# A change to a kernel

A Trainium2 kernel in raw Bass. Each change is traced through the code before it is run; then its result is given, and at the end why.

## The inputs

From the reference program:

~~~python
kernel_name = 'mk_cond_seq_d2_seqx_r4_3ef755'
~~~

The reference program's inputs, by name, type and shape:

~~~text
x: float32 [16, 256, 256]
itok_B_6_14: int32 [16]
itok_B_34_63: int32 [16]
fside_Bx16xSxS_0: float32 [16, 16, 256, 256]
mask_Bx1xSxS_bk0: bool [16, 1, 256, 256]
L0_cond_ln_g: float32 [256]
L0_cond_ln_b: float32 [256]
L0_cond_subj_emb: float32 [32, 64]
L0_cond_hyp_w1: float32 [64, 128]
L0_cond_hyp_b1: float32 [128]
L0_cond_hyp_w2: float32 [128, 128]
L0_cond_hyp_b2: float32 [128]
L0_cond_sty_w1: float32 [128, 64]
L0_cond_sty_b1: float32 [64]
L0_cond_sty_w2: float32 [64, 512]
L0_cond_sty_b2: float32 [512]
L0_cond_router_w: float32 [256, 8]
L0_cond_exp_w1: float32 [8, 256, 1024]
L0_cond_exp_b1: float32 [8, 1024]
L0_cond_exp_w2: float32 [8, 1024, 256]
L0_cond_exp_b2: float32 [8, 256]
L1_cond_W_ada: float32 [256, 512]
L1_cond_b_ada: float32 [512]
L1_cond_Wq: float32 [256, 256]
L1_cond_bq: float32 [256]
L1_cond_Wk: float32 [256, 256]
L1_cond_bk: float32 [256]
L1_cond_Wv: float32 [256, 256]
L1_cond_bv: float32 [256]
L1_cond_Wo: float32 [256, 256]
L1_cond_bo: float32 [256]
L1_cond_W1: float32 [256, 1024]
L1_cond_b1: float32 [1024]
L1_cond_W2: float32 [1024, 256]
L1_cond_b2: float32 [256]
L1_cond_g2: float32 [256]
L1_cond_beta2: float32 [256]
~~~

## The kernel

This version passes the check below. Parts that the changes do not touch are left out, as marked.

~~~python
from contextlib import ExitStack
import numpy as np
import concourse.bass as bass
from concourse import mybir
F32 = mybir.dt.float32
F32R = mybir.dt.float32r
I32 = mybir.dt.int32
U32 = mybir.dt.uint32
U8 = mybir.dt.uint8
ALU = mybir.AluOpType
ACT = mybir.ActivationFunctionType
X = mybir.AxisListType.X
P = 128
B, T, D = 16, 256, 256
J = T // P
C = D // P
E, FF = 8, 1024
F = FF // P
# ... lines 19 to 26 stand in the diff
LN_G, LN_B, HYP_B1, HYP_B2, STY_B1, STY_B2 = 0, 2, 4, 5, 6, 7
ADA_B, Q_B, K_B, FF_B1, LN2_G, LN2_B = 11, 15, 17, 19, 27, 29
FREQ, VECS = 31, 32
IDENT, BELOW, ONES, SLOT, TILE_NO, REGION_ROW, SPREAD, CONSTS = 0, 128, 256, 384, 392, 464, 472, 728
class Steps:
    def __init__(self, eng, sem, base=0):
        self.eng, self.sem, self.at = eng, sem, base
# ... lines 34 to 36 left out
    def then(self, instruction):
        self.did(instruction)
        self.eng.wait_ge(self.sem, self.at)
    def then_alone(self, instruction):
        self.did(instruction)
        wait_alone(self.eng, self.sem, self.at)
def wait_alone(eng, sem, value):
    if isinstance(value, int):
        eng.wait_ge(sem, value)
    else:
        value = eng.to_reg(value)
        eng.wait_ge(sem, 1)
        eng.wait_ge(sem, value)
def wait_free(eng, sem, value, alone=False):
    if isinstance(value, int):
        if value > 0:
            eng.wait_ge(sem, value)
    elif alone:
        wait_alone(eng, sem, value)
    else:
        eng.wait_ge(sem, value)
# ... lines 58 to 70 left out
def spread(ap, shape, at):
    return ap.unsqueeze(at).to_broadcast(shape)
def condition_and_route(nc, ctx, io, keep):
    sems = {}
    def sem(name):
        if name not in sems:
            sems[name] = ctx.enter_context(nc.semaphore(name))
        return sems[name]
    def sb(name, shape, dt=F32):
        return ctx.enter_context(nc.sbuf_tensor(name, shape, dt))
    def bank(name):
        return ctx.enter_context(nc.psum_tensor(name, [P, 512], F32))
    const, vec = keep["const"], keep["vec"]
    ident = const[:, IDENT:IDENT + P]
# ... lines 85 to 89 left out
    w1 = sb("w1", [P, E, C * FF])
    w2 = sb("w2", [P, E, F * D])
    router = sb("router", [P, C, E])
    zeros = sb("zeros", [P, D])
    xin = [sb(f"xin{i}", [P, J, D]) for i in range(2)]
# ... lines 95 to 106 left out
    columns = sb("columns", [P, 2, C * T])
    hT, h2T = [columns[:, i, :].rearrange("p (c t) -> p c t", c=C) for i in range(2)]
    token_rows = sb("token_rows", [P, 2, J * D])
    h2 = [token_rows[:, i, :].rearrange("p (j d) -> p j d", j=J) for i in range(2)]
# ... lines 111 to 124 left out
    row_i = [sb(f"row_i{i}", [P, K * J], U32) for i in range(2)]
    chosen_all = sb("chosen_all", [P, B, K * J])
    row_all = sb("row_all", [P, B, K * J])
    tiles_n = sb("tiles_n", [P, E])
    tiles_cum = [sb(f"tiles_cum{i}", [P, E]) for i in range(2)]
    delta = sb("delta", [P, E])
    pad_row = sb("pad_row", [1, E], I32)
    tile_e = sb("tile_e", [1, TILES])
# ... lines 133 to 164 stand in the diff
        sp.dma_start(const[:], io["const"]).then_inc(consts_in, 16)
        sp.dma_start(vec[:], io["vec"]).then_inc(consts_in, 16)
        for i in range(2):
# ... lines 168 to 179 stand in the diff
                sp.dma_start(xin[par][:], x_rows[bass.ds(2 * i + par, 1)].rearrange("b p j d -> p (b j) d")
                             ).then_inc(sem(f"x_in{par}"), 16)
# ... lines 182 to 189 stand in the diff
        sp.wait_ge(sem("tables_ready"), 1)
        def expert_of(t):
# ... lines 192 to 222 stand in the diff
        pool.memset(zeros[:], 0.0).then_inc(sem("zeros_set"), 1)
        pool.wait_ge(sem("half_set"), 1)
        pool.wait_ge(sem("ids_in"), 16)
        pool.indirect_dma_start(cond["emb"][0:B, :], None, io["subj_emb"],
                                bass.IndirectOffsetOnAxis(ap=cond["ids"][:, 0:1], axis=0),
                                bounds_check=SUBJ - 1, oob_is_err=False).then_inc(sem("emb_in"), 16)
# ... lines 229 to 236 left out
        def send_rows(b, par, k):
            for j in range(J):
                q = k * J + j
                pool.indirect_dma_start(dispatch, bass.IndirectOffsetOnAxis(ap=row_i[par][:, q:q + 1], axis=0),
                                        h2[par][:, j, :], None,
                                        bounds_check=E * REGION - 1, oob_is_err=False).then_inc(sem(f"row_sent{par}"), 16)
        def step(i, par, rows, cols, routed):
# ... lines 244 to 251 left out
            if cols:
# ... lines 253 to 256 left out
        pool.wait_ge(sem("row_i_ready"), B)
        pool.wait_ge(sem("h2_ready"), B)
# ... lines 259 to 271 stand in the diff
        cond_scalar(nc, act, cond, vec, sem)
        def load_experts(b):
            for dst, src in ((w1, io["w1"]), (w2, io["w2"])):
                dst, src = [ap.rearrange("p e (i n) -> p (e i) n", i=2)[:, bass.ds(b, 1), :] for ap in (dst[:], src)]
# ... lines 276 to 281 stand in the diff
                act.wait_ge(sem("gap_ready"), b - 1)
                act.activation(gap_exp[:], gap[:], ACT.Exp).then_inc(sem("gap_exp_ready"), 1)
            if rows:
                act.wait_ge(sem("xnT_done"), b + 1)
                if not (isinstance(b, int) and b == 0):
# ... lines 287 to 290 left out
            if cols:
                p = 1 - par
                own = i if par else i - 1
                act.wait_ge(sem("back_done"), b)
                if not (isinstance(own, int) and own == 0):
                    act.wait_ge(sem(f"row_sent{p}"), 16 * K * J * own)
                act.activation(h2[p], ps_back[:, :].rearrange("p (j d) -> p j d", j=J), ACT.Copy).then_inc(sem("h2_ready"), 1)
# ... lines 298 to 329 stand in the diff
    @block.tensor
    def _(pe):
        pe.wait_ge(consts_in, consts_need)
        cond_tensor(nc, pe, cond, ident, ps_h0, ps_h1, sem)
        pe.wait_ge(sem("router_in"), 16)
        def step(i, par, rows, cols, routed):
# ... lines 336 to 349 left out
            if cols:
# ... lines 351 to 363 left out
                last.then_inc(sem("back_done"), 1)
        xin_n = keep["xn"]
        pipeline(pe, step)
        def turn_in(tile):
            t = tile.t
            pe.wait_ge(sem(f"tile_in{tile.par}"), 16 * (tile.before + 1))
            if isinstance(t, int) and t == 0:
                pe.wait_ge(sem("h2_ready"), B)
                pe.wait_ge(sem("hT_ready"), C * B)
# ... lines 373 to 411 stand in the diff
                turn_in(tile.ahead(1))
            if a_tile(t - 1):
# ... lines 414 to 416 left out
    def _(dve):
        xn = keep["xn"]
        dve.wait_ge(consts_in, consts_need)
        cond_vector(nc, dve, cond, vec, ps_h0, ps_h1, gamma, beta, keep, sem)
# ... lines 421 to 423 left out
        def step(i, par, rows, cols, routed):
# ... lines 425 to 432 left out
            if rows:
                dve.bn_stats(row_stats[:, 1, :], xin[par][:, 1, :]).then_inc(sem("row_stats_done"), 1)
            if rows:
                wait_free(dve, sem("row_rstd_ready"), b, alone=True)
# ... lines 437 to 448 left out
            if routed:
                dve.wait_ge(sem("logits_done"), b - 1)
                dve.tensor_copy(logits[:], ps_logit[:, 0:n].rearrange("p (j e) -> p j e", j=J)).then_inc(sem("logits_taken"), 1)
# ... lines 452 to 464 left out
            if routed:
# ... lines 466 to 469 left out
                dve.tensor_tensor(gap[:], best[:, :, 1], best[:, :, 0], ALU.subtract).then_inc(sem("gap_ready"), 1)
            if rows:
                dve.wait_ge(sem("row_rstd_ready"), b + 1)
                wait_free(dve, sem("xnT_done"), b)
                dve.tensor_scalar(xn[:, 0, :], xin[par][:, 0, :], row_mv[:, 0, 0:1], row_rstd[:, 0:1],
                                  ALU.subtract, ALU.mult).then_inc(sem("xn_ready"), 1)
# ... lines 476 to 478 left out
            if rows:
                dve.tensor_scalar(xn[:, 1, :], xin[par][:, 1, :], row_mv[:, 1, 0:1], row_rstd[:, 1:2],
                                  ALU.subtract, ALU.mult).then_inc(sem("xn_ready"), 1)
# ... lines 482 to 501 left out
            if routed:
                dve.wait_ge(sem("route_step"), summed)
                first = gates[:, bass.ds(b - 2, 1), 0, :].rearrange("p b j -> p (b j)")
# ... lines 505 to 508 left out
                dve.tensor_tensor(count[:], ps_rank[:, n + E:n + 2 * E], count_mid[:], ALU.add).then_inc(sem("count_ready"), 1)
# ... lines 510 to 512 left out
            if routed:
# ... lines 514 to 516 left out
                dve.tensor_copy(first, gap_sum[:]).then_inc(sem("gates_ready"), 1)
# ... lines 518 to 523 left out
            if cols:
                dve.wait_ge(sem("col_step"), scale.at)
                wait_free(dve, sem("back_done"), b - 1)
# ... lines 527 to 529 left out
            if routed:
                dve.wait_ge(sem("route_step"), route.at)
                wait_free(dve, sem(f"row_sent{par}"), 16 * K * J * (i - 1))
                dve.tensor_copy(row_i[par][:], row_f[:]).then_inc(sem("row_i_ready"), 1)
                route.did(dve.tensor_copy(row_all[:, bass.ds(b - 2, 1), :].rearrange("p b q -> p (b q)"), row_f[:]))
        pipeline(dve, step)
# ... lines 536 to 543 stand in the diff
        for shift in (1, 2, 4):
            s.did(dve.tensor_copy(tiles_cum[1 - now][:, 0:shift], tiles_cum[now][:, 0:shift]))
            s.then(dve.tensor_tensor(tiles_cum[1 - now][:, shift:E], tiles_cum[now][:, shift:E], tiles_cum[now][:, 0:E - shift], ALU.add))
# ... lines 547 to 555 stand in the diff
        s.then(dve.tensor_tensor(tiles, spread(tile_e[:], [1, TILES, E], 2), spread(slot8[0:1, :], [1, TILES, E], 1), ALU.is_equal))
# ... lines 557 to 563 stand in the diff
        dve.wait_ge(sem("h2T_ready"), B)
        every = chosen_all[:].rearrange("p b q -> p (b q)")
        s.then(dve.tensor_tensor(big, spread(every, [P, B * K * J, E], 2), spread(slot8, [P, B * K * J, E], 1), ALU.is_equal))
        s.then(dve.tensor_tensor(big, big, spread(delta[:], [P, B * K * J, E], 1), ALU.mult))
        s.then(dve.tensor_reduce(every, big, X, ALU.add))
        s.then(dve.tensor_tensor(every, every, row_all[:].rearrange("p b q -> p (b q)"), ALU.add))
# ... lines 570 to 626 stand in the diff
        self.t = UNROLL * round_ + offset
        self.par = offset % 2
        self.before = UNROLL // 2 * round_ + offset // 2
    def ahead(self, n):
        return Tile(self.round, self.offset + n)
def a_tile(t):
    return not isinstance(t, int) or 0 <= t < TILES
# ... lines 634 to 642 left out
def pipeline(eng, step):
# ... lines 644 to 647 left out
    with eng.Fori(2, B // 2) as i:
        step(i, 0, True, True, True)
# ... lines 650 to 661 stand in the diff
        "t_int": sb("t_int", [P, B], I32), "t": sb("t", [P, B]), "q": sb("q", [P, B]), "qh": sb("qh", [P, B]),
        "ql": sb("ql", [P, B]), "r": sb("r", [P, B]), "angle": sb("angle", [P, 2, B]), "turns": sb("turns", [P, 2, B]),
        "wave": sb("wave", [P, 2, B]), "half": sb("half", [P, 2, B]),
    }
def cond_tensor(nc, pe, w, ident, ps_a, ps_b, sem):
    pe.wait_ge(sem("emb_in"), 16)
# ... lines 668 to 678 stand in the diff
    last.then_inc(sem("cond_product"), 1)
    pe.wait_ge(sem("wave_ready"), 1)
    for m in range(2 * C):
        for c in range(C):
            last = pe.matmul(ps_b[:, m * B:(m + 1) * B], w["ada_w"][:, c, m * P:(m + 1) * P], w["wave"][:, c, :],
                             start=(c == 0), stop=(c == C - 1))
    last.then_inc(sem("cond_product"), 1)
def cond_scalar(nc, act, w, vec, sem):
# ... lines 687 to 691 left out
    act.activation(w["log"][:], w["exp"][:], ACT.Ln, bias=1.0).then_inc(sem("soft_log_ready"), 1)
    act.wait_ge(sem("sine_ready"), 1)
    act.activation(w["half"][:], w["turns"][:], ACT.Tanh, scale=0.5).then_inc(sem("tanh_ready"), 1)
def cond_vector(nc, dve, w, vec, ps_a, ps_b, gamma, beta, keep, sem):
    s = Steps(dve, sem("cond_step"))
    dve.wait_ge(sem("cond_in"), 16 * 6)
# ... lines 698 to 708 left out
        last = dve.tensor_scalar(w["angle"][:, i, :], w["q"][:], vec[:, FREQ:FREQ + 1], None, ALU.mult)
    s.then(last)
    for i in range(2):
        last = dve.tensor_scalar(w["turns"][:, i, :], w["angle"][:, i, :], 1.0 / (2 * np.pi), 0.25 * i, ALU.mult, ALU.add)
# ... lines 713 to 719 left out
    dve.wait_ge(sem("cond_product"), 1)
    dve.tensor_copy(w["embT"][:], ps_a[0:SE, 0:B]).then_inc(sem("cond_layer"), 1)
    dve.wait_ge(sem("cond_product"), 2)
    dve.tensor_scalar(w["a1"][:], ps_b[0:SH, 0:B], vec[:, HYP_B1:HYP_B1 + 1], 0.0, ALU.add, ALU.max).then_inc(sem("cond_layer"), 1)
    dve.wait_ge(sem("cond_product"), 3)
    dve.tensor_scalar(w["a2"][:], ps_a[0:SH, 0:B], vec[:, HYP_B2:HYP_B2 + 1], None, ALU.add).then_inc(sem("cond_layer"), 1)
    dve.wait_ge(sem("cond_product"), 4)
    dve.tensor_scalar(w["a3"][:], ps_b[0:SH // 2, 0:B], vec[0:SH // 2, STY_B1:STY_B1 + 1], 0.0, ALU.add, ALU.max).then_inc(sem("cond_layer"), 1)
    dve.wait_ge(sem("cond_product"), 5)
    for c in range(C):
        dve.tensor_scalar(w["pre"][:, c, :], ps_a[:, c * B:(c + 1) * B], vec[:, STY_B2 + c:STY_B2 + c + 1], None, ALU.add)
        last = dve.tensor_scalar(beta[:, c, :], ps_a[:, (C + c) * B:(C + c + 1) * B], vec[:, STY_B2 + C + c:STY_B2 + C + c + 1], None, ALU.add)
# ... lines 732 to 740 left out
    dve.wait_ge(sem("cond_product"), 6)
    for c in range(C):
        dve.tensor_scalar(keep["scale"][:, c, :], ps_b[:, c * B:(c + 1) * B], vec[:, ADA_B + c:ADA_B + c + 1], 1.0, ALU.add, ALU.add)
        last = dve.tensor_scalar(keep["shift"][:, c, :], ps_b[:, (C + c) * B:(C + c + 1) * B],
                                 vec[:, ADA_B + C + c:ADA_B + C + c + 1], None, ALU.add)
    s.then(last)
CHUNK = 2
PIECES = H // CHUNK
RING = PIECES // 2
# ... lines 750 to 752 left out
GROUP = 4
# ... lines 754 to 761 left out
def transformer(nc, ctx, io, keep):
    sems = {}
    def sem(name):
        if name not in sems:
            sems[name] = ctx.enter_context(nc.semaphore(name))
        return sems[name]
    def sb(name, shape, dt=F32):
        return ctx.enter_context(nc.sbuf_tensor(name, shape, dt))
    def bank(name):
        return ctx.enter_context(nc.psum_tensor(name, [P, 512], F32))
    const, vec, gates, out_row = keep["const"], keep["vec"], keep["gates"], keep["out_row"]
    scale, shift, xn = keep["scale"], keep["shift"], keep["xn"]
    ident = const[:, IDENT:IDENT + P]
# ... lines 775 to 779 left out
    w1 = {n: sb(f"ff1_{n}", [P, C, FF], F32R) for n in ("hi", "lo")}
    w2 = {n: sb(f"ff2_{n}", [P, F, D], F32R) for n in ("hi", "lo")}
    bv, bo, b2 = [sb(n, [P, D]) for n in ("bv", "bo", "b2")]
# ... lines 783 to 800 left out
    bias = sb("bias", [P, RING, CHUNK, J * T])
# ... lines 802 to 812 left out
    hT_part = {n: sb(f"hT_{n}", [P, C, T], F32R) for n in ("hi", "lo")}
    tanh_f = sb("tanh_f", [P, 4, T])
    up_f = sb("up_f", [P, 4, T])
    act_part = {n: sb(f"act_{n}", [P, F, T], F32R) for n in ("hi", "lo")}
# ... lines 817 to 823 left out
    b1_row = probT[:, 0:2, :, :].rearrange("p h j t -> p (h j t)")
# ... lines 825 to 833 left out
    def _(sp):
# ... lines 835 to 837 left out
        def load_mask(n):
            wait_free(sp, sem("mask_taken"), n, alone=True)
            sp.dma_start(mask[:], mask_rows[bass.ds(n, 1)].rearrange("b p j k -> p (b j) k")).then_inc(sem("mask_in"), 16)
        def load_bias(n, c):
            wait_free(sp, sem("p_turned"), H * n + CHUNK * (c - RING + 1), alone=True)
# ... lines 843 to 845 left out
        def keep_rows(n, par):
            sp.wait_ge(sem("xmT_ready"), C * (n + 1))
            wait_free(sp, sem("wo_done"), n - 1, alone=True)
            sp.dma_start(xmT_kept[par][:], xmT[:]).then_inc(sem("xm_kept"), 16)
        def send_parts(n):
            wait_free(sp, sem("stack_in"), 16 * 16 * n, alone=True)
# ... lines 852 to 869 left out
        def step(n, par):
# ... lines 871 to 878 left out
            if exists(n - 2):
                sp.wait_ge(sem("result_ready"), n - 1)
                sp.dma_start(out_rows[bass.ds(n - 2, 1)].rearrange("b p j d -> p (b j) d"), result[:]).then_inc(sem("out_sent"), 16)
# ... lines 882 to 898 left out
    def _(pool):
# ... lines 900 to 904 left out
        def gather(n):
            wait_free(pool, sem("src_read"), n)
            wait_free(pool, sem("xmT_ready"), C * n)
            pool.tensor_copy(gate_now[:], gates[:, bass.ds(n, 1), :, :].rearrange("p b k j -> p (b k j)")).then_inc(sem("entry_cols"), 1)
            pool.tensor_copy(mod_now[:, 0, :], scale[:, :, bass.ds(n, 1)].rearrange("p c b -> p (c b)")).then_inc(sem("entry_cols"), 1)
            pool.tensor_copy(mod_now[:, 1, :], shift[:, :, bass.ds(n, 1)].rearrange("p c b -> p (c b)")).then_inc(sem("entry_cols"), 1)
            pool.tensor_copy(row_now[:], out_row[:, bass.ds(n, 1), :].rearrange("p b q -> p (b q)")).then_inc(sem("entry_cols"), 1)
            wait_alone(pool, sem("entry_cols"), 4 * (n + 1))
# ... lines 913 to 919 stand in the diff
            pool.tensor_tensor(act_part["lo"][:, 2 * pair:2 * pair + 2, :], up_f[:, at:at + 2, :],
                               act_part["hi"][:, 2 * pair:2 * pair + 2, :].bitcast(F32), ALU.subtract).then_inc(sem("act_split"), 1)
# ... lines 922 to 926 left out
        def prepare_sum(n):
            pool.wait_ge(sem("x3_ready"), n + 1)
            wait_free(pool, sem("out_sent"), 16 * n)
            pool.tensor_tensor(x3b[:], x3[:], spread(b2[:], [P, J, D], 1), ALU.add).then_inc(sem("x3b_ready"), 1)
# ... lines 931 to 945 left out
    def _(act):
        for dst, name in ((wq, "wq"), (wk, "wk"), (wv, "wv")):
            act.dma_start(dst[:], io[name]).then_inc(sem("qkv_in"), 16)
        act.dma_start(bv[:], io["rows"][0].partition_broadcast(P)).then_inc(sem("qkv_in"), 16)
        act.wait_ge(sem("rows_in"), 16 * K * J)
        for i, dst in enumerate((bo, b2)):
            act.dma_start(dst[:], io["rows"][1 + i].partition_broadcast(P)).then_inc(sem("layer_in"), 16)
# ... lines 953 to 955 left out
        act.dma_start(b1_row, io["ff_b1"].partition_broadcast(P)).then_inc(sem("layer_in"), 16)
        for i, dst in enumerate(w2_raw):
            act.dma_start(dst, io["ff_w2"][:, 2 * i:2 * i + 2, :].rearrange("p f d -> p (f d)")).then_inc(sem("layer_in"), 16)
        def exponentials(n, h, par):
            act.wait_ge(sem("neg_ready"), J * (H * n + h + 1))
            for j in range(J):
                act.activation(head_rows(h, j), head_rows(h, j), ACT.Exp, scale=-1.0,
                               bias=neg_max[par][:, h, j:j + 1], accum_out=total[par][:, h, j:j + 1]).then_inc(sem("p_ready"), 1)
        def take_probT(n, h):
            act.wait_ge(sem("p_turned"), H * n + h + 1)
            wait_free(act, sem("pv_done"), GROUPS * n + h // GROUP - 1)
            act.activation(probT[:, h % (2 * GROUP), :, :], halves(ps_p[h % 2][:, :]), ACT.Copy).then_inc(sem("pT_scalar"), 1)
# ... lines 968 to 975 left out
        def upper(n, which, bank, shift_by):
            act.wait_ge(sem(f"{which}_done"), n + 1)
            wait_free(act, sem("split_sent"), 64 * n)
            for m in range(C):
                act.activation(part[f"{which}_hi"][:, m, :], bank[:, m * T:(m + 1) * T], ACT.Identity,
                               bias=shift_by[:, m:m + 1]).then_inc(sem(f"{which}_split"), 1)
        def take_ctx(n, g):
            act.wait_ge(sem("pv_done"), GROUPS * n + (g + 1) * (GROUPS // 2))
            wait_free(act, sem("wo_done"), n)
            act.activation(ctxT[:, g, :], ps_ctx[:, g * T:(g + 1) * T], ACT.Copy).then_inc(sem("ctx_taken"), 1)
        def take_hT(n):
            act.wait_ge(sem("h_turned"), n + 1)
            wait_free(act, sem("ff1_done"), 4 * n)
            act.activation(hT_part["hi"][:], halves(ps_k[:, :]), ACT.Identity, bias=1.0).then_inc(sem("hT_upper"), 1)
# ... lines 990 to 998 left out
            act.activation(act_part["hi"][:, 2 * pair:2 * pair + 2, :], up_f[:, at:at + 2, :], ACT.Copy).then_inc(sem("act_upper"), 1)
        def step(n, par):
            for h in range(H):
                ahead, head = neighbour(n, h, 1)
# ... lines 1003 to 1030 left out
    def _(pe):
# ... lines 1032 to 1042 left out
        def turn_probs(n, h):
            pe.wait_ge(sem("p_ready"), J * (H * n + h + 1))
            before, head = neighbour(n, h, -2)
# ... lines 1046 to 1157 left out
        def step(n, par):
            for h in range(H):
                ahead, head = neighbour(n, h, 2)
# ... lines 1161 to 1193 left out
                if h % GROUP == 1:
                    before, head = neighbour(n, h, -GROUP - 1)
# ... lines 1196 to 1199 left out
    def _(dve):
# ... lines 1201 to 1205 left out
            dve.wait_ge(sem("rows_in"), 16 * K * J * (n + 1))
# ... lines 1207 to 1296 left out
            dve.scalar_tensor_tensor(hT_part["lo"][:], halves(ps_k[:, :]), 1.0, hT_part["hi"][:].bitcast(F32),
                                     ALU.add, ALU.subtract).then_inc(sem("hT_split"), 1)
# ... lines 1299 to 1333 left out
                dve.tensor_copy(w1["hi"][:, c, :], w1_raw[c]).then_inc(sem("w_upper"), 1)
            for i in range(4):
                dve.tensor_scalar(w2["hi"][:, 2 * i:2 * i + 2, :].rearrange("p f d -> p (f d)"), w2_raw[i], 0.5, None,
                                  ALU.mult).then_inc(sem("w_upper"), 1)
            dve.wait_ge(sem("w_upper"), C + 4)
            for c in range(C):
                dve.tensor_tensor(w1["lo"][:, c, :], w1_raw[c], w1["hi"][:, c, :].bitcast(F32), ALU.subtract)
            for i in range(4):
                last = dve.scalar_tensor_tensor(w2["lo"][:, 2 * i:2 * i + 2, :].rearrange("p f d -> p (f d)"), w2_raw[i], 0.5,
                                                w2["hi"][:, 2 * i:2 * i + 2, :].rearrange("p f d -> p (f d)").bitcast(F32),
                                                ALU.mult, ALU.subtract)
            last.then_inc(sem("setup_done"), 1)
        def step(n, par):
            if isinstance(n, int) and n == -1:
                prepare_attention()
            for h in range(H):
                ahead, head = neighbour(n, h, 1)
# ... lines 1351 to 1401 left out
def layers(nc, io):
    with ExitStack() as ctx:
        keep = {
            "const": ctx.enter_context(nc.sbuf_tensor("const", [P, CONSTS], F32)),
            "vec": ctx.enter_context(nc.sbuf_tensor("vec", [P, VECS], F32)),
            "gates": ctx.enter_context(nc.sbuf_tensor("gates", [P, B, K, J], F32)),
            "out_row": ctx.enter_context(nc.sbuf_tensor("out_row", [P, B, K * J], U32)),
            "scale": ctx.enter_context(nc.sbuf_tensor("scale", [P, C, B], F32)),
            "shift": ctx.enter_context(nc.sbuf_tensor("shift", [P, C, B], F32)),
            "xn": ctx.enter_context(nc.sbuf_tensor("xn", [P, J, D], F32)),
# ... lines 1412 to 1418 stand in the diff
            condition_and_route(nc, first, io, keep)
        with ExitStack() as second:
            transformer(nc, second, io, keep)
def kernel(**inputs):
# ... lines 1423 to 1425 left out
    def first(name):
        return given["L0_cond_" + name]
    def second(name):
        return given["L1_cond_" + name]
    def columns(v):
# ... lines 1431 to 1446 left out
    arrays = {
        "x": given["x"].reshape(B * T, D),
        "subject": given["itok_B_6_14"].reshape(B, 1).view(np.uint32),
        "timestep": given["itok_B_34_63"],
        "bias": given["fside_Bx16xSxS_0"],
        "mask": given["mask_Bx1xSxS_bk0"].reshape(B, T, T).view(np.uint32),
        "vec": vec, "const": const,
        "subj_emb": first("subj_emb"), "hyp_w1": first("hyp_w1"), "hyp_w2": first("hyp_w2"),
        "sty_w1": first("sty_w1"), "sty_w2": first("sty_w2"),
# ... lines 1456 to 1462 stand in the diff
        "rows": np.stack([second("bv"), second("bo"), second("b2")]),
    }
    arrays = {k: np.ascontiguousarray(v) for k, v in arrays.items()}
    nc = bacc.Bacc("TRN2", target_bir_lowering=False, num_devices=1)
    io = {k: nc.dram_tensor(k + "_dram", v.shape, mybir.dt.from_np(v.dtype), kind="ExternalInput").ap() for k, v in arrays.items()}
    io["out"] = nc.dram_tensor("out_dram", (B * T, D), F32, kind="ExternalOutput").ap()
# ... lines 1469 to 1471 left out
~~~

## The check

Each version is built for the chip and then run in the instruction-level simulator with its race detector on. The run must end, and the outputs must be finite and agree with the reference within bounds. A version can fail by a data race, a semaphore race, a deadlock, NaN or inf, wrong values, a read of memory that it has not written, or a refusal by the build. The simulator fills memory that was never written with NaN and refuses most reads of bytes that still belong to an earlier tile.

## Change 1, to the kernel above

~~~diff
--- before.py
+++ after.py
@@ -19,8 +19,9 @@
 K = 2
 H, HD = 16, 16
 SUBJ, SE, SH = 32, 64, 128
-REGION = B * T + P
-TILES = (K * B * T - P) // P + E
+TOK = 256
+REGION = B * T + TOK
+TILES = (K * B * T - TOK) // TOK + E
 MAGIC = 8388608.0
 MASKED = -2.0 ** 127
 LARGEST = 3.0e38
@@ -133,32 +134,36 @@
     tile_ok = sb("tile_ok", [1, TILES])
     tile_row = sb("tile_row", [1, TILES])
     tile_tab = sb("tile_tab", [1, 2, TILES], I32)
-    htok = [xin[0][:, i, :] for i in range(2)]
-    y = xin[1][:, 0, :]
-    hid = token_rows[:].rearrange("p i n -> p (i n)")
-    htokT = {n: sb(f"htokT_{n}", [P, C, P], F32R) for n in ("hi", "lo")}
-    hidT = {n: sb(f"hidT_{n}", [P, FF], F32R) for n in ("hi", "lo")}
+    htok = [buf[:] for buf in xin]
+    y = h2
+    hid = columns[:].rearrange("p i n -> p (i n)").rearrange("p (s m) -> p s m", s=HID_SLOTS)
+    htokT = {n: sb(f"htokT_{n}", [P, C, TOK], F32R) for n in ("hi", "lo")}
+    hidT = {n: sb(f"hidT_{n}", [P, F, TOK], F32R) for n in ("hi", "lo")}
     w1_part = {n: sb(f"w1_{n}", [P, PARTS, 512], F32R) for n in ("hi", "lo")}
     w2_part = {n: sb(f"w2_{n}", [P, PARTS, 512], F32R) for n in ("hi", "lo")}
-    b1 = [sb(f"b1_row{i}", [P, FF]) for i in range(2)]
+    b1 = sb("b1_columns", [P, E, F])
     b2 = [sb(f"b2_row{i}", [P, D]) for i in range(2)]
     big = columns[:, 0, :].rearrange("p (q e) -> p q e", e=E)
-    tiles = b1[1][0:1, 0:TILES * E].rearrange("p (t e) -> p t e", e=E)
-    ada_w = b1[0][:].rearrange("p (c n) -> p c n", c=C)
-    sty_w2 = b1[1][0:SH // 2, 0:2 * D]
-    ps_t, ps_h0, ps_h1, ps_th0, ps_th1, ps_y = [bank(n) for n in ("ps_t", "ps_h0", "ps_h1", "ps_th0", "ps_th1", "ps_y")]
-    ps_logit, ps_rank, ps_back = ps_th0, ps_th1, ps_y
-    ps_h, ps_th = [ps_h0, ps_h1], [ps_th0, ps_th1]
+    tiles = columns[0:1, 1, 0:TILES * E].rearrange("p (t e) -> p t e", e=E)
+    ps_t = bank("ps_t")
+    ps_h = [bank(f"ps_h{i}") for i in range(F // 2)]
+    ps_y = [bank(f"ps_y{j}") for j in range(J)]
+    ps_h0, ps_h1, ps_logit, ps_rank = ps_h
+    ps_back = ps_y[0]
     x_rows = io["x"].rearrange("(b j p) d -> b p j d", j=J, p=P)
     dispatch, expert_out = io["dispatch"], io["expert_out"]
     consts_in = keep["consts_in"]
     consts_need = 16 * 2
-    cond = cond_weights(nc, sb, ada_w, sty_w2)
+    cond = cond_weights(nc, sb, w1[:, E - 1, :])
     def w1_piece(e, k):
         start = (k % C) * FF + (k // C) * 512
         return w1[:, bass.ds(e, 1), start:start + 512].rearrange("p e n -> p (e n)")
     def w2_piece(e, k):
         return w2[:, bass.ds(e, 1), k * 512:(k + 1) * 512].rearrange("p e n -> p (e n)")
+    def lower_pair(eng, t, g):
+        rows = slice(2 * g, 2 * g + 2)
+        slots = slice(2 * g % HID_SLOTS, 2 * g % HID_SLOTS + 2)
+        return eng.tensor_tensor(hidT["lo"][:, rows, :], hid[:, slots, :], hidT["hi"][:, rows, :].bitcast(F32), ALU.subtract)
     block = ctx.enter_context(nc.Block())
     @block.sync
     def _(sp):
@@ -168,12 +173,13 @@
             sp.dma_start(xin[i][:], x_rows[i]).then_inc(sem(f"x_in{i}"), 16)
         sp.dma_start(cond["t_int"][:], io["timestep"].partition_broadcast(P)).then_inc(sem("cond_in"), 16)
         sp.dma_start(cond["ids"][:], io["subject"]).then_inc(sem("ids_in"), 16)
-        sp.dma_start(cond["hyp_w1"][:], io["hyp_w1"]).then_inc(sem("cond_in"), 16)
-        sp.dma_start(cond["hyp_w2"][:], io["hyp_w2"]).then_inc(sem("cond_in"), 16)
-        sp.dma_start(cond["sty_w1"][:], io["sty_w1"]).then_inc(sem("cond_in"), 16)
+        sp.dma_start(cond["hyp_w1"], io["hyp_w1"]).then_inc(sem("cond_in"), 16)
+        sp.dma_start(cond["hyp_w2"], io["hyp_w2"]).then_inc(sem("cond_in"), 16)
+        sp.dma_start(cond["sty_w1"], io["sty_w1"]).then_inc(sem("cond_in"), 16)
         sp.dma_start(cond["sty_w2"], io["sty_w2"]).then_inc(sem("cond_in"), 16)
         sp.dma_start(cond["ada_w"], io["ada_w"]).then_inc(sem("cond_in"), 16)
         sp.dma_start(router[:], io["router"]).then_inc(sem("router_in"), 16)
+        sp.dma_start(b1[:], io["b1"]).then_inc(sem("b1_in"), 16)
         with sp.Fori(1, B // 2) as i:
             for par in range(2):
                 wait_alone(sp, sem("xn_ready"), J * (2 * i + par - 1))
@@ -182,8 +188,9 @@
         sp.wait_ge(sem("zeros_set"), 1)
         sp.wait_ge(sem("pad_ready"), 1)
         for e in range(E):
-            row = sp.value_load(pad_row[0:1, e:e + 1], min_val=0, max_val=E * REGION - P)
-            sp.dma_start(dispatch[bass.ds(row, P), :], zeros[:]).then_inc(sem("pad_sent"), 16)
+            row = sp.value_load(pad_row[0:1, e:e + 1], min_val=0, max_val=E * REGION - TOK)
+            sp.dma_start(dispatch[bass.ds(row, TOK), :].rearrange("(j p) d -> p j d", p=P), spread(zeros[:], [P, J, D], 1)
+                         ).then_inc(sem("pad_sent"), 16)
         for par in range(2):
             sp.wait_ge(sem(f"row_sent{par}"), 16 * K * J * (B // 2))
         sp.wait_ge(sem("pad_sent"), 16 * E)
@@ -192,31 +199,28 @@
             return sp.value_load(tile_tab[0:1, 0, bass.ds(t, 1)], min_val=0, max_val=E - 1)
         def load(tile):
             wait_free(sp, sem("tile_turned"), tile.t - 1, alone=True)
-            row = sp.value_load(tile_tab[0:1, 1, bass.ds(tile.t, 1)], min_val=0, max_val=E * REGION - P)
-            sp.dma_start(htok[tile.par], dispatch[bass.ds(row, P), :]).then_inc(sem(f"tile_in{tile.par}"), 16)
-        def load_b1(tile):
-            wait_free(sp, sem("hid_ready"), 2 * (tile.t - 1), alone=True)
-            row = io["b1"][bass.ds(expert_of(tile.t), 1), :].rearrange("e n -> (e n)")
-            sp.dma_start(b1[tile.par][:], row.partition_broadcast(P)).then_inc(sem(f"b1_in{tile.par}"), 16)
+            row = sp.value_load(tile_tab[0:1, 1, bass.ds(tile.t, 1)], min_val=0, max_val=E * REGION - TOK)
+            sp.dma_start(htok[tile.par], dispatch[bass.ds(row, TOK), :].rearrange("(j p) d -> p j d", p=P)
+                         ).then_inc(sem(f"tile_in{tile.par}"), 16)
         def load_b2(tile):
             wait_free(sp, sem("y_ready"), tile.t - 1, alone=True)
             row = io["b2"][bass.ds(expert_of(tile.t), 1), :].rearrange("e n -> (e n)")
             sp.dma_start(b2[tile.par][:], row.partition_broadcast(P)).then_inc(sem(f"b2_in{tile.par}"), 16)
-        def store(t):
-            sp.wait_ge(sem("y_ready"), t + 1)
-            sp.dma_start(expert_out[bass.ds(t * P, P), :], y).then_inc(sem("y_sent"), 16)
+        def store(tile):
+            sp.wait_ge(sem("y_ready"), tile.t + 1)
+            sp.dma_start(expert_out[bass.ds(tile.t * TOK, TOK), :].rearrange("(j p) d -> p j d", p=P), y[tile.par]
+                         ).then_inc(sem(f"y_sent{tile.par}"), 16)
         def body(tile):
             if a_tile(tile.t + 2):
                 load(tile.ahead(2))
-                load_b1(tile.ahead(2))
             if a_tile(tile.t - 1):
-                store(tile.t - 1)
+                store(tile.ahead(-1))
             if a_tile(tile.t + 1):
                 load_b2(tile.ahead(1))
         load(Tile(0, 0))
-        load_b1(Tile(0, 0))
         tile_loop(sp, body)
-        sp.wait_ge(sem("y_sent"), 16 * TILES)
+        for par in range(2):
+            sp.wait_ge(sem(f"y_sent{par}"), 16 * ((TILES + 1 - par) // 2))
     @block.gpsimd
     def _(pool):
         pool.memset(minus_half[:], -0.5).then_inc(sem("half_set"), 1)
@@ -259,13 +263,23 @@
         for k in range(K):
             send_rows(B - 1, 1, k)
         pool.wait_ge(sem("tables_ready"), 1)
+        def lower_hidden(t, g):
+            wait_alone(pool, sem("hid_rounded"), 2 * t + g // 2 + 1)
+            lower_pair(pool, t, g).then_inc(sem("hidT_odd"), 1)
+        def lower_w2(t, e, k):
+            wait_alone(pool, sem("w2_upper"), PARTS * t + k + 1)
+            pool.tensor_tensor(w2_part["lo"][:, k, :], w2_piece(e, k), w2_part["hi"][:, k, :].bitcast(F32),
+                               ALU.subtract).then_inc(sem("w2_split"), 1)
         def body(tile):
-            if a_tile(tile.t):
-                e = pool.value_load(tile_tab[0:1, 0, bass.ds(tile.t, 1)], min_val=0, max_val=E - 1)
-                for k in range(PARTS):
-                    wait_alone(pool, sem("w2_upper"), PARTS * tile.t + k + 1)
-                    pool.tensor_tensor(w2_part["lo"][:, k, :], w2_piece(e, k), w2_part["hi"][:, k, :].bitcast(F32),
-                                       ALU.subtract).then_inc(sem("w2_split"), 1)
+            t = tile.t
+            if a_tile(t):
+                e = pool.value_load(tile_tab[0:1, 0, bass.ds(t, 1)], min_val=0, max_val=E - 1)
+                lower_hidden(t, 1)
+                lower_w2(t, e, 0)
+                lower_w2(t, e, 1)
+                lower_hidden(t, 3)
+                lower_w2(t, e, 2)
+                lower_w2(t, e, 3)
         tile_loop(pool, body)
     @block.scalar
     def _(act):
@@ -276,6 +290,8 @@
                 act.dma_start(dst, src).then_inc(sem("w_in"), 16)
         def step(i, par, rows, cols, routed):
             b = 2 * i + par
+            if isinstance(i, int) and b == 3:
+                act.wait_ge(sem("cond_product"), 6)
             if rows:
                 load_experts(b)
             if routed:
@@ -298,32 +314,40 @@
         pipeline(act, step)
         def take_in(t):
             act.wait_ge(sem("tile_turned"), t + 1)
-            wait_free(act, sem("w1_used"), PARTS * t)
-            act.activation(htokT["hi"][:], ps_t[:, 0:C * P].rearrange("p (c m) -> p c m", c=C), ACT.Copy).then_inc(sem("htokT_upper"), 1)
-        def relu(t):
-            act.wait_ge(sem("hid_turned"), t + 1)
-            wait_free(act, sem("w2_used"), PARTS * t)
-            for i in range(2):
-                act.activation(hidT["hi"][:, i * 512:(i + 1) * 512], ps_th[i][:, :], ACT.Relu).then_inc(sem("hidT_upper"), 1)
-        def upper_w1(t):
-            e = act.value_load(tile_tab[0:1, 0, bass.ds(t, 1)], min_val=0, max_val=E - 1)
-            for k in range(PARTS):
-                wait_free(act, sem("w1_used"), PARTS * (t - 1) + k + 1, alone=True)
-                act.activation(w1_part["hi"][:, k, :], w1_piece(e, k), ACT.Copy).then_inc(sem("w1_upper"), 1)
-        def upper_w2(t):
-            e = act.value_load(tile_tab[0:1, 0, bass.ds(t, 1)], min_val=0, max_val=E - 1)
-            for k in range(PARTS):
-                wait_free(act, sem("w2_used"), PARTS * (t - 1) + k + 1, alone=True)
-                act.activation(w2_part["hi"][:, k, :], w2_piece(e, k), ACT.Copy).then_inc(sem("w2_upper"), 1)
+            wait_free(act, sem("up_done"), F * t)
+            act.activation(htokT["hi"][:], ps_t[:, :].rearrange("p (c m) -> p c m", c=C), ACT.Copy).then_inc(sem("htokT_upper"), 1)
+        def relu(t, e, f):
+            wait_alone(act, sem("up_done"), F * t + f + 1)
+            if f % 2 == 0:
+                g = f // 2
+                wait_free(act, sem("hidT_odd" if g % 2 else "hidT_even"), 2 * t + g // 2, alone=True)
+            act.activation(hid[:, f % HID_SLOTS, :], ps_h[f // 2][:, (f % 2) * TOK:(f % 2 + 1) * TOK], ACT.Relu,
+                           bias=b1[:, bass.ds(e, 1), f:f + 1].rearrange("p e f -> p (e f)")).then_inc(sem("hid_ready"), 1)
+        def upper_w1(t, e, k):
+            wait_free(act, sem("up_done"), F * (t - 1) + 4 * (k // C + 1), alone=True)
+            act.activation(w1_part["hi"][:, k, :], w1_piece(e, k), ACT.Copy).then_inc(sem("w1_upper"), 1)
+        def upper_w2(t, e, k):
+            wait_free(act, sem("w2_used"), PARTS * (t - 1) + k + 1, alone=True)
+            act.activation(w2_part["hi"][:, k, :], w2_piece(e, k), ACT.Copy).then_inc(sem("w2_upper"), 1)
+        def expert_of(t):
+            return act.value_load(tile_tab[0:1, 0, bass.ds(t, 1)], min_val=0, max_val=E - 1)
         def body(tile):
             t = tile.t
-            if a_tile(t - 1):
-                relu(t - 1)
+            if a_tile(t):
+                e = expert_of(t)
+                for f in range(4):
+                    relu(t, e, f)
             if a_tile(t + 1):
-                upper_w1(t + 1)
+                ahead = expert_of(t + 1)
+                for k in range(PARTS):
+                    upper_w1(t + 1, ahead, k)
                 take_in(t + 1)
             if a_tile(t):
-                upper_w2(t)
+                for f, pieces in ((4, ()), (5, (0,)), (6, (1,)), (7, (2, 3))):
+                    relu(t, e, f)
+                    for k in pieces:
+                        upper_w2(t, e, k)
+        act.wait_ge(sem("b1_in"), 16)
         act.wait_ge(sem("w_in"), 16 * 2 * B)
         act.wait_ge(sem("tables_ready"), 1)
         tile_loop(act, body)
@@ -373,39 +397,36 @@
             else:
                 pe.wait_ge(sem("htokT_split"), t)
             for c in range(C):
-                last = pe.transpose(ps_t[:, c * P:(c + 1) * P], htok[tile.par][:, c * P:(c + 1) * P], ident)
+                for j in range(J):
+                    last = pe.transpose(ps_t[:, c * TOK + j * P:c * TOK + (j + 1) * P], htok[tile.par][:, j, c * P:(c + 1) * P], ident)
             last.then_inc(sem("tile_turned"), 1)
         def up(t):
             pe.wait_ge(sem("htokT_split"), t + 1)
-            for k in range(PARTS):
-                i, c = k // C, k % C
-                pe.wait_ge(sem("w1_split"), PARTS * t + k + 1)
-                if c == 0:
-                    wait_free(pe, sem("hid_ready"), 2 * t + i - 1)
-                for n, (a, b) in enumerate(PASSES):
-                    last = pe.matmul(ps_h[i][:, :], htokT[a][:, c, :], w1_part[b][:, k, :],
-                                     start=(c == 0 and n == 0), stop=(c == C - 1 and n == 2))
-                last.then_inc(sem("w1_used"), 1)
-        def turn_hidden(t):
-            pe.wait_ge(sem("hid_ready"), 2 * (t + 1))
-            wait_free(pe, sem("hidT_split"), 2 * t)
             for f in range(F):
-                last = pe.transpose(ps_th[f // 4][:, (f % 4) * P:(f % 4 + 1) * P], hid[:, f * P:(f + 1) * P], ident)
-            last.then_inc(sem("hid_turned"), 1)
+                if f % 4 == 0:
+                    pe.wait_ge(sem("w1_split"), PARTS * t + C * (f // 4 + 1))
+                if f % 2 == 0:
+                    wait_free(pe, sem("hid_ready"), F * (t - 1) + f + 2)
+                for c in range(C):
+                    for n, (a, b) in enumerate(PASSES):
+                        last = pe.matmul(ps_h[f // 2][:, (f % 2) * TOK:(f % 2 + 1) * TOK],
+                                         w1_part[a][:, C * (f // 4) + c, (f % 4) * P:(f % 4 + 1) * P], htokT[b][:, c, :],
+                                         start=(c == 0 and n == 0), stop=(c == C - 1 and n == 2))
+                last.then_inc(sem("up_done"), 1)
         def down(t):
-            pe.wait_ge(sem("hidT_split"), 2 * (t + 1))
             wait_free(pe, sem("y_ready"), t)
             for k in range(PARTS):
                 pe.wait_ge(sem("w2_split"), PARTS * t + k + 1)
+                pe.wait_ge(sem("hidT_odd" if k % 2 else "hidT_even"), 2 * t + k // 2 + 1)
                 for f in (2 * k, 2 * k + 1):
-                    for n, (a, b) in enumerate(PASSES):
-                        last = pe.matmul(ps_y[:, 0:D], hidT[a][:, f * P:(f + 1) * P], w2_part[b][:, k, (f % 2) * D:(f % 2 + 1) * D],
-                                         start=(f == 0 and n == 0), stop=(f == F - 1 and n == 2))
+                    for j in range(J):
+                        for n, (a, b) in enumerate(PASSES):
+                            last = pe.matmul(ps_y[j][:, 0:D], hidT[a][:, f, j * P:(j + 1) * P],
+                                             w2_part[b][:, k, (f % 2) * D:(f % 2 + 1) * D],
+                                             start=(f == 0 and n == 0), stop=(f == F - 1 and n == 2))
                 last.then_inc(sem("w2_used"), 1)
         def body(tile):
             t = tile.t
-            if a_tile(t - 1):
-                turn_hidden(t - 1)
             if a_tile(t):
                 up(t)
             if a_tile(t + 1):
@@ -536,8 +557,8 @@
         s = Steps(dve, sem("table_step"))
         dve.tensor_copy(pad_row[:], count[0:1, :]).then_inc(sem("pad_ready"), 1)
         s.then(dve.tensor_tensor(tiles_n[:], count[:], region_row, ALU.subtract))
-        s.then(dve.tensor_scalar(tiles_n[:], tiles_n[:], float(P - 1), 1.0 / P, ALU.add, ALU.mult))
-        s.then(dve.tensor_scalar(tiles_n[:], tiles_n[:], -(P - 1) / (2.0 * P), MAGIC, ALU.add, ALU.add))
+        s.then(dve.tensor_scalar(tiles_n[:], tiles_n[:], float(TOK - 1), 1.0 / TOK, ALU.add, ALU.mult))
+        s.then(dve.tensor_scalar(tiles_n[:], tiles_n[:], -(TOK - 1) / (2.0 * TOK), MAGIC, ALU.add, ALU.add))
         s.then(dve.tensor_scalar(tiles_n[:], tiles_n[:], -MAGIC, None, ALU.add))
         s.then(dve.tensor_copy(tiles_cum[0][:], tiles_n[:]))
         now = 0
@@ -547,9 +568,10 @@
             now = 1 - now
         cum = tiles_cum[now]
         s.then(dve.tensor_tensor(delta[:], cum[:], tiles_n[:], ALU.subtract))
-        s.then(dve.tensor_scalar(delta[:], delta[:], float(P), None, ALU.mult))
+        s.then(dve.tensor_scalar(delta[:], delta[:], float(TOK), None, ALU.mult))
         s.then(dve.tensor_tensor(delta[:], delta[:], region_row, ALU.subtract))
         tile_no = const[0:1, TILE_NO:TILE_NO + TILES]
+        dve.wait_ge(sem("back_done"), B)
         s.then(dve.tensor_tensor(tiles, spread(tile_no, [1, TILES, E], 2), spread(cum[0:1, :], [1, TILES, E], 1), ALU.is_ge))
         s.then(dve.tensor_reduce(tile_e[:], tiles, X, ALU.add))
         s.then(dve.tensor_scalar(tile_e[:], tile_e[:], float(E - 1), None, ALU.min))
@@ -557,7 +579,7 @@
         s.then(dve.tensor_tensor(tiles, tiles, spread(delta[0:1, :], [1, TILES, E], 1), ALU.mult))
         s.did(dve.tensor_reduce(tile_row[:], tiles, X, ALU.add))
         s.then(dve.tensor_scalar(tile_ok[:], tile_no, cum[0:1, E - 1:E], None, ALU.is_lt))
-        s.then(dve.scalar_tensor_tensor(tile_row[:], tile_no, float(P), tile_row[:], ALU.mult, ALU.subtract))
+        s.then(dve.scalar_tensor_tensor(tile_row[:], tile_no, float(TOK), tile_row[:], ALU.mult, ALU.subtract))
         s.then(dve.tensor_tensor(tile_row[:], tile_row[:], tile_ok[:], ALU.mult))
         s.did(dve.tensor_copy(tile_tab[:, 0, :], tile_e[:]))
         dve.tensor_copy(tile_tab[:, 1, :], tile_row[:]).then_inc(sem("tables_ready"), 1)
@@ -570,57 +592,51 @@
         s.did(dve.tensor_copy(out_row[:], chosen_all[:]))
         dve.wait_ge(sem("w_in"), 16 * 2 * B)
         dve.wait_ge(sem("tables_ready"), 1)
-        def lower_hidden(t):
-            for i in range(2):
-                dve.wait_ge(sem("hidT_upper"), 2 * t + i + 1)
-                cols = slice(i * 512, (i + 1) * 512)
-                dve.scalar_tensor_tensor(hidT["lo"][:, cols], ps_th[i][:, :], 0.0, hidT["hi"][:, cols].bitcast(F32),
-                                         ALU.max, ALU.subtract).then_inc(sem("hidT_split"), 1)
-        def take_hidden(tile, i):
-            t = tile.t
-            dve.wait_ge(sem("w1_used"), PARTS * t + C * (i + 1))
-            if i == 0:
-                dve.wait_ge(sem(f"b1_in{tile.par}"), 16 * (tile.before + 1))
-                wait_free(dve, sem("hid_turned"), t)
-            dve.tensor_tensor(hid[:, i * 512:(i + 1) * 512], ps_h[i][:, :], b1[tile.par][:, i * 512:(i + 1) * 512],
-                              ALU.add).then_inc(sem("hid_ready"), 1)
+        def split_hidden(t, g):
+            dve.wait_ge(sem("hid_ready"), F * t + 2 * (g + 1))
+            wait_free(dve, sem("w2_used"), PARTS * (t - 1) + g + 1)
+            rows = slice(2 * g, 2 * g + 2)
+            slots = slice(2 * g % HID_SLOTS, 2 * g % HID_SLOTS + 2)
+            rounded = dve.tensor_copy(hidT["hi"][:, rows, :], hid[:, slots, :])
+            if g % 2:
+                rounded.then_inc(sem("hid_rounded"), 1)
+            else:
+                rounded.then_inc(sem("hid_upper"), 1)
+                dve.wait_ge(sem("hid_upper"), 2 * t + g // 2 + 1)
+                lower_pair(dve, t, g).then_inc(sem("hidT_even"), 1)
         def lower_w1(t, e, k):
             wait_alone(dve, sem("w1_upper"), PARTS * t + k + 1)
             dve.tensor_tensor(w1_part["lo"][:, k, :], w1_piece(e, k), w1_part["hi"][:, k, :].bitcast(F32),
                               ALU.subtract).then_inc(sem("w1_split"), 1)
         def lower_tokens(t):
             dve.wait_ge(sem("htokT_upper"), t + 1)
-            dve.tensor_tensor(htokT["lo"][:], ps_t[:, 0:C * P].rearrange("p (c m) -> p c m", c=C), htokT["hi"][:].bitcast(F32),
+            dve.tensor_tensor(htokT["lo"][:], ps_t[:, :].rearrange("p (c m) -> p c m", c=C), htokT["hi"][:].bitcast(F32),
                               ALU.subtract).then_inc(sem("htokT_split"), 1)
         def take_out(tile):
             t = tile.t
             dve.wait_ge(sem("w2_used"), PARTS * (t + 1))
             dve.wait_ge(sem(f"b2_in{tile.par}"), 16 * (tile.before + 1))
-            wait_free(dve, sem("y_sent"), 16 * t)
-            dve.tensor_tensor(y, ps_y[:, 0:D], b2[tile.par][:], ALU.add).then_inc(sem("y_ready"), 1)
+            wait_free(dve, sem(f"y_sent{tile.par}"), 16 * tile.before)
+            for j in range(J):
+                last = dve.tensor_tensor(y[tile.par][:, j, :], ps_y[j][:, 0:D], b2[tile.par][:], ALU.add)
+            last.then_inc(sem("y_ready"), 1)
         def body(tile):
             t = tile.t
             if a_tile(t + 1):
                 e = dve.value_load(tile_tab[0:1, 0, bass.ds(t + 1, 1)], min_val=0, max_val=E - 1)
-            if a_tile(t - 1):
-                lower_hidden(t - 1)
+                for k in range(PARTS):
+                    lower_w1(t + 1, e, k)
+                lower_tokens(t + 1)
             if a_tile(t):
-                take_hidden(tile, 0)
-            if a_tile(t + 1):
-                lower_w1(t + 1, e, 0)
-                lower_w1(t + 1, e, 1)
-            if a_tile(t):
-                take_hidden(tile, 1)
-            if a_tile(t + 1):
-                lower_tokens(t + 1)
-                lower_w1(t + 1, e, 2)
-                lower_w1(t + 1, e, 3)
+                for g in range(F // 2):
+                    split_hidden(t, g)
             if a_tile(t - 1):
                 take_out(tile.ahead(-1))
         tile_loop(dve, body)
 PASSES = (("hi", "hi"), ("hi", "lo"), ("lo", "hi"))
 PARTS = 4
 UNROLL = 4
+HID_SLOTS = 4
 class Tile:
     def __init__(self, round_, offset):
         self.round, self.offset = round_, offset
@@ -650,12 +666,13 @@
         step(i, 1, True, True, True)
     step(B // 2, 0, False, True, True)
     step(B // 2, 1, False, False, True)
-def cond_weights(nc, sb, ada_w, sty_w2):
+def cond_weights(nc, sb, room):
+    def place(rows, start, width):
+        return room[0:rows, start:start + width]
     return {
         "ids": sb("ids", [B, 1], U32), "emb": sb("emb", [B, SE]), "embT": sb("embT", [SE, B]),
-        "hyp_w1": sb("hyp_w1", [SE, SH]), "hyp_w2": sb("hyp_w2", [SH, SH]),
-        "sty_w1": sb("sty_w1", [SH, SH // 2]), "sty_w2": sty_w2,
-        "ada_w": ada_w,
+        "ada_w": place(P, 0, 2 * C * D).rearrange("p (c n) -> p c n", c=C), "sty_w2": place(SH // 2, 1024, 2 * D),
+        "hyp_w1": place(SE, 1536, SH), "hyp_w2": place(SH, 1664, SH), "sty_w1": place(SH, 1792, SH // 2),
         "a1": sb("a1", [SH, B]), "a2": sb("a2", [SH, B]), "a3": sb("a3", [SH // 2, B]),
         "pre": sb("pre", [P, C, B]), "neg": sb("neg", [P, C, B]), "low": sb("low", [P, C, B]),
         "exp": sb("exp", [P, C, B]), "log": sb("log", [P, C, B]),
@@ -668,11 +685,11 @@
     pe.wait_ge(sem("cond_in"), 16 * 6)
     pe.transpose(ps_a[0:SE, 0:B], w["emb"][:, :], ident[0:B, 0:B]).then_inc(sem("cond_product"), 1)
     pe.wait_ge(sem("cond_layer"), 1)
-    pe.matmul(ps_b[0:SH, 0:B], w["hyp_w1"][:, :], w["embT"][:, :], start=True, stop=True).then_inc(sem("cond_product"), 1)
+    pe.matmul(ps_b[0:SH, 0:B], w["hyp_w1"], w["embT"][:, :], start=True, stop=True).then_inc(sem("cond_product"), 1)
     pe.wait_ge(sem("cond_layer"), 2)
-    pe.matmul(ps_a[0:SH, 0:B], w["hyp_w2"][:, :], w["a1"][:, :], start=True, stop=True).then_inc(sem("cond_product"), 1)
+    pe.matmul(ps_a[0:SH, 0:B], w["hyp_w2"], w["a1"][:, :], start=True, stop=True).then_inc(sem("cond_product"), 1)
     pe.wait_ge(sem("cond_layer"), 3)
-    pe.matmul(ps_b[0:SH // 2, 0:B], w["sty_w1"][:, :], w["a2"][:, :], start=True, stop=True).then_inc(sem("cond_product"), 1)
+    pe.matmul(ps_b[0:SH // 2, 0:B], w["sty_w1"], w["a2"][:, :], start=True, stop=True).then_inc(sem("cond_product"), 1)
     pe.wait_ge(sem("cond_layer"), 4)
     for m in range(2 * C):
         last = pe.matmul(ps_a[:, m * B:(m + 1) * B], w["sty_w2"][:, m * P:(m + 1) * P], w["a3"][:, :], start=True, stop=True)
@@ -913,7 +930,7 @@
             for q in range(K * J):
                 pool.indirect_dma_start(picked_rows[:, q, :], None, io["expert_out"],
                                         bass.IndirectOffsetOnAxis(ap=row_now[:, q:q + 1], axis=0),
-                                        bounds_check=TILES * P - 1, oob_is_err=False).then_inc(sem("rows_in"), 16)
+                                        bounds_check=TILES * TOK - 1, oob_is_err=False).then_inc(sem("rows_in"), 16)
         def lower_gelu(n, pair):
             wait_alone(pool, sem("act_upper"), 4 * n + pair + 1)
             at = 2 * pair % 4
@@ -1412,7 +1429,7 @@
             "consts_in": ctx.enter_context(nc.semaphore("consts_in")),
         }
         io["dispatch"] = nc.dram_tensor("dispatch", (E * REGION, D), F32, kind="Internal").ap()
-        io["expert_out"] = nc.dram_tensor("expert_out", (TILES * P, D), F32, kind="Internal").ap()
+        io["expert_out"] = nc.dram_tensor("expert_out", (TILES * TOK, D), F32, kind="Internal").ap()
         for name in ("q_hi", "q_lo", "k_hi", "k_lo"):
             io[name] = nc.dram_tensor(name + "_rows", (D, T), F32, kind="Internal").ap()
         with ExitStack() as first:
@@ -1456,7 +1473,7 @@
         "ada_w": chunks(second("W_ada")), "router": chunks(first("router_w")),
         "w1": first("exp_w1").reshape(E, C, P, FF).transpose(2, 0, 1, 3).reshape(P, E, C * FF),
         "w2": first("exp_w2").reshape(E, F, P, D).transpose(2, 0, 1, 3).reshape(P, E, F * D),
-        "b1": first("exp_b1"), "b2": first("exp_b2"),
+        "b1": first("exp_b1").reshape(E, F, P).transpose(2, 0, 1), "b2": first("exp_b2"),
         "wq": chunks(second("Wq")), "wk": chunks(second("Wk")), "wv": chunks(second("Wv")), "wo": chunks(second("Wo")[ctx_rows]),
         "ff_w1": chunks(second("W1")), "ff_w2": chunks(second("W2")),
         "ff_b1": second("b1"),
~~~

### Trace

1. The hunks in the diff's order.
 - Constants: TOK=256, REGION=4352, TILES=39.
 - Buffers: `htok` is all of `xin`, `y` is `h2`, `hid` is four 256-wide slots of `columns`. `htokT` and `hidT` double. `b1` becomes [P,E,F]. `tiles` moves to `columns[0:1,1]`. Condition weights move into `w1[:, E-1, :]`. PSUM holds ps_t, four ps_h, two ps_y.
 - SP: 256-row padding, load and store; `b1_in`, `y_sent0/1`; `load_b1` removed.
 - Pool: lowers odd hidden pairs and w2.
 - ACT: `cond_product` wait at b==3; relu with bias from `ps_h`; new order.
 - PE: hidden is produced already transposed, `up_done` added, `turn_hidden` removed.
 - DVE: TOK in the tables, a `back_done` wait, `split_hidden`, `take_out`.
 - Condition operands are now APs; bounds and DRAM size follow TOK, and the b1 layout becomes [P,E,F].

2. Are 39 tiles enough? The worst case is (8192-8)/256 floored, 31, plus 8, giving 39. The constant area 392..464 has 72 columns. Rounding: n=1 gives 1-0.498=0.502, so 1; n=256 gives 1.498, so 1; n=257 gives 1.502, so 2. Padding from count 4096 ends at 4352, exactly REGION. An unused tile has row 0, and region 0 is written up to count+256. The tables agree.

3. Condition weights: ada_w takes 0..1024, sty_w2 1024..1536, hyp_w1 1536..1664, hyp_w2 1664..1792, sty_w1 1792..1856, inside C*FF=2048. Could `load_experts` overwrite them early? Expert 7 is loaded at b=14 and 15. `act.wait_ge(sem("cond_product"), 6)` comes at b=3, when that head step is unrolled, and the Fori starts at i=2. The increments are one transpose, three matmuls, the sty group and the ada group: six. The PE reaches six through DVE and the earlier `cond_scalar`, not through ACT's pipeline, so the wait makes no cycle.

4. `tiles` in `columns[:,1]`: 39*8=312 columns of 512. It covers h2T, whose PE reads end with `back_done`. `dve.wait_ge(sem("back_done"), B)` precedes the first write. `big` uses `columns[:,0]` after `tables_ready`, so can relu write `hid` underneath it? relu(0,0) waits for `up_done` 1, `up(0)` waits for `w1_split` 2, and DVE issues `lower_w1(0)` after the waited `s.then` steps on `big`. Ordered.

5. `y`=h2 and `htok`=xin. SP waits for both `row_sent` totals, `pad_sent` and `tables_ready` before its first load. `take_out(0)` follows `tile_in0`, `tile_turned`, `htokT_split`, `up` and `w2_used`. For tile 5, par=1, before=2: `y_sent1` must reach 32, the stores of tiles 1 and 3. The final waits are 16*20 and 16*19, matching 20 even and 19 odd tiles. `ahead(-1)` from offset 0 gives par 1 and before 2r-1, correct.

6. Layout of `up`: for f=5,c=1 the piece is 2*1+1=3, starting at FF+512; columns 128..256 of it are features 640..767. Output is [feature, token], and `b1` reshaped (E,F,P)->(P,E,F) supplies feature f*128+p. `down` takes `hidT[:, f, j*P:(j+1)*P]` as the stationary operand and writes token half j. Values follow the reference.

7. Hidden slots: g=0 and g=2 share slots 0-1. relu(t,0) waits for `hidT_even` 2t, relu(t,4) for 2t+1; odd pairs likewise. `split_hidden(0,0)` has a negative `w2_used` threshold and skips. For tile 3,g=2 it waits for 4*2+3=11, piece 2 of tile 2. Pool's lower half follows `hid_rounded`. No overwrite.

8. Cycle test at a middle tile t. PE runs up(t), turn_in(t+1), down(t-1). ACT runs relu 0-3, upper_w1(t+1), take_in(t+1), relu 4-7 with upper_w2(t). DVE lowers w1 and tokens, then splits hidden. relu(t,4) needs split(t,0), which needs down(t-1) piece 0, whose inputs date from body t-1. Pool's g=3 needs relu 7, after upper_w2 pieces 0 and 1. No cycle; the printed body has that PE order except for the omitted call under `a_tile(t - 1)`.

9. Space: removed are 8192 bytes of b1 rows and 1280 of small weights. Added are 2048 (`htokT`), 8192 (`hidT`) and 256 (`b1`), so +1024, less 640 for shorter tables. Growth is 384 bytes; a full total cannot be formed. PSUM uses 7 banks of 8.

10. New operands: Pool's subtract touches only SBUF. The relu bias is a [P,1] AP at a register offset; ScalarE takes `[128,1]` pointer operands, and the Trainium skill does not say that a register offset is forbidden there. Open but not shown as a fault.

11. PSUM in `up`: bank `ps_h[f // 2]` holds 512 fp32, f even in columns 0..255, f odd in 256..511. What orders PE and ACT within a bank? PE finishes f=0 and increments `up_done` to 8t+1. ACT's `wait_alone(act, sem("up_done"), F * t + f + 1)` passes for f=0 at 8t+1 and reads `ps_h[0][:, 0:TOK]`. PE has no wait before f=1, because `if f % 2 == 0:` guards the `hid_ready` wait. Its six matmuls write `ps_h[0][:, TOK:2*TOK]` at once, on the same partitions.

12. Does the even wait close it? At f=0 the threshold 8(t-1)+2 covers the previous tile's two reads, so reuse across tiles is safe. At f=1 nothing waits for relu(t,0). Bytes are disjoint and the even group is complete, so the clear at `start` loses no sum. The bank and all four quadrants are shared, though. The Trainium skill's PSUM page says a TensorE write and a ScalarE read in one bank and quadrant collide even at disjoint columns, and that guarding must be by bank. The old `take_hidden` read `ps_h[i]` only after both chunks of that bank. The same gap recurs at f=2/3 in every tile.

13. Other banks: `ps_t` is rewritten only after `htokT_split`. `ps_y[0]` and `ps_y[1]` are read after `w2_used` 4(t+1), and PE waits for `y_ready` t before writing again. ACT and DVE read `ps_t` in sequence through `htokT_upper`. These are guarded.

14. Weighing: tables, layouts, slot reuse and progress hold. The exposed fault is the unordered PE write beside ACT's read in banks `ps_h[0]` and `ps_h[1]`, first met in tile 0 between f=0 and f=1. The forecast is a PSUM bank conflict, counted as a data race. The remaining doubt is whether the detector works by bank or by byte, since by byte the two halves are disjoint.

Verdict before the run: it fails with a data race (chance of passing: 42 in 100).

### Result

The version failed with a data race.

~~~text
PsumBankConflict: PSUM bank conflict (core 0): Activation READ(ps_h0) and the earlier PE WRITE(ps_h0) both use PSUM bank 1, partitions 0-31, and nothing orders them: the earlier instruction is PE instruction #256 and engine Activation is only synchronized with PE instructions through #250.
Prior Instruction I-3631 :  PE Matmult out=[dt.float32@ps_h0_set+256:[[512, 128], [1, 256]]] in=[dt.float32r@htokT_hi_set+256:[[512, 128], [1, 256]], dt.float32r@w1_lo_set+640:[[2048, 128], [1, 128]]] start_tensor_calc=False stop_tensor_calc=True tile_size=(128, 128) tile_position=(0, 0)  update:S[up_done]++1
Current Instruction I-1582 : ACT Activation out=[dt.float32@columns_set:[[1024, 128], [1, 256]]] in=[dt.float32@ps_h0_set:[[512, 128], [1, 256]], dt.float32@b1_columns_set:R[Activation_tmp_1580][[64, 128], [1, 1]], 1, 0] func=ActivationFunctionType.Relu  update:S[hid_ready]++1
~~~

## Trying a fix

Steps 11 and 12 found this. ACT I-1582 is `relu` at f=0 reading `ps_h0`; PE I-3631 (#256), at `ps_h0_set+256`, is the sixth f=1 matmul. Synchronization ends at #250, f=0's last. The `up_done` wait must cover both chunks of each bank.

~~~diff
--- before.py
+++ after.py
@@ -318,5 +318,5 @@
             act.activation(htokT["hi"][:], ps_t[:, :].rearrange("p (c m) -> p c m", c=C), ACT.Copy).then_inc(sem("htokT_upper"), 1)
         def relu(t, e, f):
-            wait_alone(act, sem("up_done"), F * t + f + 1)
+            wait_alone(act, sem("up_done"), F * t + 2 * (f // 2 + 1))
             if f % 2 == 0:
                 g = f // 2
~~~

Both reads of each `ps_h` bank now follow both of its chunks, through thresholds 8t+2, 8t+4, 8t+6 and 8t+8. The existing even-f `hid_ready` wait keeps the next tile's writes behind both reads. No cycle arises, since PE waits for nothing between f even and f odd. No semaphore or space is added. A later fault hidden behind this early stop, in the slot handshakes or an omitted line, is the remaining risk. Chance of passing: 85 in 100.

The patched version passed the check.

The passing run confirms that the whole-bank threshold removes the reported conflict and that no later fault or deadlock shows in the simulator; the patched version was not run on a chip. The patch cures the fault. It gives up only the start of the even chunk's `relu` while PE still computes the odd chunk, which is the overlap that bank exclusion forbids. The printed lines show no other place to mend.

## Why change 1 failed

The deciding rule is exclusion by bank × quadrant, stated by the Trainium skill's PSUM page; disjoint columns do not help. In the earlier kernel `take_hidden` waited for `w1_used` at `PARTS * t + C * (i + 1)`, the whole of bank `ps_h[i]`. On a chip, where the read and the write overlap in time, colliding reads mostly return wrong data, with `PSUM_COLLISION`.

The trace in hindsight. The forecast was right. Step 11 decided it by setting ACT's threshold beside PE's wait at even `f` only, and step 12 showed that this wait covers only reuse across tiles. The recounts of steps 2, 5, 7 and 9 that give 39 tiles, thresholds 32 and 11, 20 and 19 stores and 384 bytes of growth hold.

The result settles the doubt of step 14: the detector goes by bank. It also shows that the build accepted the `relu` bias at a register offset, the point that step 10 left open. Steps 3, 4 and 8 leaned partly on left-out lines: the body of `pipeline`, the PE reads of `h2T`, and the call under `a_tile(t - 1)`. The patched version keeps all of these and passed.

To carry over. When a change packs two separately signalled results into the same quadrants of one PSUM bank, check that every matmul into them is ordered against every read of either half by another engine: the reader waits for the last matmul, or the later matmul waits for the reader where that closes no cycle.
